# Rescheduling of the chunk loop's key units and score matmuls, and key-scale inversion done in two halves

A Trainium2 kernel in raw Bass, reviewed for correctness before it was run.

## The reference

~~~python
import numpy as np
import jax
import jax.numpy as jnp
def _softmax(x, axis=-1):
    return jax.nn.softmax(x, axis=axis)
def _gelu(x):
    return jax.nn.gelu(x, approximate=True)
def _silu(x):
    return jax.nn.silu(x)
def _sigmoid(x):
    return jax.nn.sigmoid(x)
def _layernorm(x, axis=-1, eps=1e-05):
    m = jnp.mean(x, axis=axis, keepdims=True)
    v = jnp.var(x, axis=axis, keepdims=True)
    return (x - m) / jnp.sqrt(v + eps)
def _scatter_add(tgt, idx, src, axis=0):
    return tgt.at[idx].add(src)
def _segment_sum(src, seg, n):
    return jax.ops.segment_sum(src, seg, n)
kernel_name = 'mk_decoder_postln_d1_seqx_r8_5c6ec9'
def setup_inputs(seed: int=0):
    np.random.seed(seed)
    _w = jnp.asarray
    def _rec_inputs():
        import jax
        import jax.numpy as jnp
        _rk = jax.random.key(seed)
        x = -0.0003929 + 0.9999 * jax.random.normal(jax.random.fold_in(_rk, 1), (16, 64, 256), jnp.float32)
        _lenS = 64 - jax.random.randint(jax.random.fold_in(_rk, 7), (16,), 0, max(1, 64 // 4) + 1, jnp.int32)
        _lenS2 = 64 - jax.random.randint(jax.random.fold_in(_rk, 8), (16,), 0, max(1, 64 // 4) + 1, jnp.int32)
        _ctx_1024P = jax.random.normal(jax.random.fold_in(_rk, 11), (16, 16, 128), jnp.float32)
        _ctx_1024c = jax.random.dirichlet(jax.random.fold_in(_rk, 511), 0.3 * jnp.ones((16,), jnp.float32), (16, 64))
        _ctx_1024t = jnp.einsum('bsk,bkd->bsd', _ctx_1024c, _ctx_1024P)
        _ctx_1024t = _ctx_1024t * jax.lax.rsqrt(jnp.mean(jnp.square(_ctx_1024t)) + 1e-12) * 0.953939
        ctx_1024 = 0.000227908 + 0.99994 * (_ctx_1024t + 0.3 * jax.random.normal(jax.random.fold_in(_rk, 611), (16, 64, 128), jnp.float32))
        return (x, ctx_1024)
    x, ctx_1024 = _rec_inputs()
    def _L0_attn_setup():
        import jax, jax.numpy as jnp
        import numpy as np
        EPS = 1e-06
        CHUNK = 16
        def _ln(x, g, b):
            mu = jnp.mean(x, -1, keepdims=True)
            var = jnp.var(x, -1, keepdims=True)
            xhat = (x - mu) * jax.lax.rsqrt(var + EPS)
            return g * xhat + b
        def chunk_ttt_linear(q, k, v, w, b, eta, scale=1.0):
            B, T, H, D = q.shape
            NC = T // CHUNK
            q = q * scale
            qc = q.reshape(B, NC, CHUNK, H, D).swapaxes(0, 1)
            kc = k.reshape(B, NC, CHUNK, H, D).swapaxes(0, 1)
            vc = v.reshape(B, NC, CHUNK, H, D).swapaxes(0, 1)
            ec = eta.reshape(B, NC, CHUNK, H).swapaxes(0, 1)
            tri = jnp.tril(jnp.ones((CHUNK, CHUNK), bool))
            S0 = jnp.zeros((B, H, D, D), q.dtype)
            def step(S, inp):
                qi, ki, vi, ei = inp
                kh = jnp.einsum('bchd,bhde->bche', ki, S)
                target = vi - ki
                mu = jnp.mean(kh, -1, keepdims=True)
                rstd = jax.lax.rsqrt(jnp.var(kh, -1, keepdims=True) + EPS)
                kh_hat = (kh - mu) * rstd
                g = w * kh_hat + b - target
                gw = g * w
                v_new = (gw - jnp.mean(gw, -1, keepdims=True) - kh_hat * jnp.mean(gw * kh_hat, -1, keepdims=True)) * rstd
                A = jnp.einsum('bchd,bshd->bhcs', qi, ki)
                A = jnp.where(tri, A, 0.0) * jnp.transpose(ei, (0, 2, 1))[:, :, None, :]
                qh = jnp.einsum('bchd,bhde->bche', qi, S) - jnp.einsum('bhcs,bshe->bche', A, v_new)
                o = qi + _ln(qh, w, b)
                S = S - jnp.einsum('bchd,bche->bhde', ki * ei[..., None], v_new)
                return (S, o)
            S_fin, o = jax.lax.scan(step, S0, (qc, kc, vc, ec))
            o = o.swapaxes(0, 1).reshape(B, T, H, D)
            return (o, S_fin)
        key = jax.random.key(seed)
        ks = jax.random.split(key, 11)
        B, T, D, H = (2, 512, 256, 16)
        Dh = D // H
        std = 0.02
        x = jax.random.normal(ks[0], (B, T, D), jnp.float32)
        Wq = jax.random.normal(ks[1], (D, D), jnp.float32) * std
        Wk = jax.random.normal(ks[2], (D, D), jnp.float32) * std
        Wv = jax.random.normal(ks[3], (D, D), jnp.float32) * std
        Wo = jax.random.normal(ks[4], (D, D), jnp.float32) * std
        Wbeta = jax.random.normal(ks[5], (D, H), jnp.float32) * std
        ln_w = 1.0 + jax.random.normal(ks[6], (H, Dh), jnp.float32) * std
        ln_b = jax.random.normal(ks[7], (H, Dh), jnp.float32) * std
        Wg1 = jax.random.normal(ks[8], (D, Dh), jnp.float32) * std
        Wg2 = jax.random.normal(ks[9], (Dh, D), jnp.float32) * std
        norm_w = 1.0 + jax.random.normal(ks[10], (D,), jnp.float32) * std
        return dict(x=x, Wq=Wq, Wk=Wk, Wv=Wv, Wo=Wo, Wbeta=Wbeta, ln_w=ln_w, ln_b=ln_b, Wg1=Wg1, Wg2=Wg2, norm_w=norm_w)
    _L0_attn_all = _L0_attn_setup()
    _L0_attn_in = {k: v for k, v in _L0_attn_all.items() if k in ('Wq', 'Wk', 'Wv', 'Wo', 'Wbeta', 'ln_w', 'ln_b', 'Wg1', 'Wg2', 'norm_w')}
    del _L0_attn_all
    def _L0_xattn_setup():
        import jax, jax.numpy as jnp
        import numpy as np
        EPS = 1e-05
        def rmsnorm(x, g, eps=EPS):
            var = jnp.mean(jnp.square(x), axis=-1, keepdims=True)
            return x * jax.lax.rsqrt(var + eps) * g
        key = jax.random.key(seed)
        ks = jax.random.split(key, 8)
        B, Sq, Skv = (2, 512, 64)
        dim, cdim, H, D = (256, 128, 16, 128)
        inner = H * D
        s = lambda f: 1.0 / np.sqrt(f)
        return {'hidden_states': jax.random.normal(ks[0], (B, Sq, dim), jnp.float32), 'encoder_hidden_states': jax.random.normal(ks[1], (B, Skv, cdim), jnp.float32), 'Wq': jax.random.normal(ks[2], (dim, inner), jnp.float32) * s(dim), 'Wk': jax.random.normal(ks[3], (cdim, inner), jnp.float32) * s(cdim), 'Wv': jax.random.normal(ks[4], (cdim, inner), jnp.float32) * s(cdim), 'Wo': jax.random.normal(ks[5], (inner, dim), jnp.float32) * s(inner), 'gq': jnp.ones((D,), jnp.float32), 'gk': jnp.ones((D,), jnp.float32)}
    _L0_xattn_all = _L0_xattn_setup()
    _L0_xattn_in = {k: v for k, v in _L0_xattn_all.items() if k in ('Wq', 'Wk', 'Wv', 'Wo', 'gq', 'gk')}
    del _L0_xattn_all
    def _L0_ffn_setup():
        import jax, jax.numpy as jnp
        import numpy as np
        QMAX = 127.0
        EPS = 1e-08
        def _quant_dequant(v, axis):
            scale = jnp.max(jnp.abs(v), axis=axis, keepdims=True) / QMAX
            scale = jnp.maximum(scale, EPS)
            q = jnp.clip(jnp.round(v / scale), -QMAX, QMAX)
            return q * scale
        def _ste(v, axis):
            return v + jax.lax.stop_gradient(_quant_dequant(v, axis) - v)
        key = jax.random.key(seed)
        k1, k2, k3 = jax.random.split(key, 3)
        H, I = (256, 704)
        x = jax.random.normal(k1, (4, 256, H), dtype=jnp.float32)
        w_gate_up = jax.random.normal(k2, (2 * I, H), dtype=jnp.float32) * H ** (-0.5)
        w_down = jax.random.normal(k3, (H, I), dtype=jnp.float32) * I ** (-0.5)
        return {'x': x, 'w_gate_up': w_gate_up, 'w_down': w_down}
    _L0_ffn_all = _L0_ffn_setup()
    _L0_ffn_in = {k: v for k, v in _L0_ffn_all.items() if k in ('w_gate_up', 'w_down')}
    del _L0_ffn_all
    return {'x': x, 'ctx_1024': ctx_1024, 'L0_attn_Wq': _L0_attn_in['Wq'], 'L0_attn_Wk': _L0_attn_in['Wk'], 'L0_attn_Wv': _L0_attn_in['Wv'], 'L0_attn_Wo': _L0_attn_in['Wo'], 'L0_attn_Wbeta': _L0_attn_in['Wbeta'], 'L0_attn_ln_w': _L0_attn_in['ln_w'], 'L0_attn_ln_b': _L0_attn_in['ln_b'], 'L0_attn_Wg1': _L0_attn_in['Wg1'], 'L0_attn_Wg2': _L0_attn_in['Wg2'], 'L0_attn_norm_w': _L0_attn_in['norm_w'], 'L0_xattn_Wq': _L0_xattn_in['Wq'], 'L0_xattn_Wk': _L0_xattn_in['Wk'], 'L0_xattn_Wv': _L0_xattn_in['Wv'], 'L0_xattn_Wo': _L0_xattn_in['Wo'], 'L0_xattn_gq': _L0_xattn_in['gq'], 'L0_xattn_gk': _L0_xattn_in['gk'], 'L0_ffn_w_gate_up': _L0_ffn_in['w_gate_up'], 'L0_ffn_w_down': _L0_ffn_in['w_down']}
def reference(x, ctx_1024, L0_attn_Wq, L0_attn_Wk, L0_attn_Wv, L0_attn_Wo, L0_attn_Wbeta, L0_attn_ln_w, L0_attn_ln_b, L0_attn_Wg1, L0_attn_Wg2, L0_attn_norm_w, L0_xattn_Wq, L0_xattn_Wk, L0_xattn_Wv, L0_xattn_Wo, L0_xattn_gq, L0_xattn_gk, L0_ffn_w_gate_up, L0_ffn_w_down):
    import jax
    import jax.numpy as jnp
    def _L0_attn_ref(x, Wq, Wk, Wv, Wo, Wbeta, ln_w, ln_b, Wg1, Wg2, norm_w):
        import jax, jax.numpy as jnp
        import numpy as np
        EPS = 1e-06
        CHUNK = 16
        def _ln(x, g, b):
            mu = jnp.mean(x, -1, keepdims=True)
            var = jnp.var(x, -1, keepdims=True)
            xhat = (x - mu) * jax.lax.rsqrt(var + EPS)
            return g * xhat + b
        def chunk_ttt_linear(q, k, v, w, b, eta, scale=1.0):
            B, T, H, D = q.shape
            NC = T // CHUNK
            q = q * scale
            qc = q.reshape(B, NC, CHUNK, H, D).swapaxes(0, 1)
            kc = k.reshape(B, NC, CHUNK, H, D).swapaxes(0, 1)
            vc = v.reshape(B, NC, CHUNK, H, D).swapaxes(0, 1)
            ec = eta.reshape(B, NC, CHUNK, H).swapaxes(0, 1)
            tri = jnp.tril(jnp.ones((CHUNK, CHUNK), bool))
            S0 = jnp.zeros((B, H, D, D), q.dtype)
            def step(S, inp):
                qi, ki, vi, ei = inp
                kh = jnp.einsum('bchd,bhde->bche', ki, S)
                target = vi - ki
                mu = jnp.mean(kh, -1, keepdims=True)
                rstd = jax.lax.rsqrt(jnp.var(kh, -1, keepdims=True) + EPS)
                kh_hat = (kh - mu) * rstd
                g = w * kh_hat + b - target
                gw = g * w
                v_new = (gw - jnp.mean(gw, -1, keepdims=True) - kh_hat * jnp.mean(gw * kh_hat, -1, keepdims=True)) * rstd
                A = jnp.einsum('bchd,bshd->bhcs', qi, ki)
                A = jnp.where(tri, A, 0.0) * jnp.transpose(ei, (0, 2, 1))[:, :, None, :]
                qh = jnp.einsum('bchd,bhde->bche', qi, S) - jnp.einsum('bhcs,bshe->bche', A, v_new)
                o = qi + _ln(qh, w, b)
                S = S - jnp.einsum('bchd,bche->bhde', ki * ei[..., None], v_new)
                return (S, o)
            S_fin, o = jax.lax.scan(step, S0, (qc, kc, vc, ec))
            o = o.swapaxes(0, 1).reshape(B, T, H, D)
            return (o, S_fin)
        B, T, D = x.shape
        H, Dh = ln_w.shape
        q = jax.nn.silu(x @ Wq).reshape(B, T, H, Dh)
        k = (x @ Wk).reshape(B, T, H, Dh)
        k = k * jax.lax.rsqrt(jnp.sum(k * k, -1, keepdims=True) + EPS)
        v = (x @ Wv).reshape(B, T, H, Dh)
        beta = jax.nn.sigmoid(x @ Wbeta) * 2.0
        o, _ = chunk_ttt_linear(q, k, v, ln_w, ln_b, beta, 1.0)
        gate = x @ Wg1 @ Wg2
        og = o * jax.nn.sigmoid(gate.reshape(B, T, H, Dh))
        og = og * jax.lax.rsqrt(jnp.mean(og * og, -1, keepdims=True) + EPS)
        o = og.reshape(B, T, D) * norm_w
        return o @ Wo
    def _L0_xattn_ref(hidden_states, encoder_hidden_states, Wq, Wk, Wv, Wo, gq, gk):
        import jax, jax.numpy as jnp
        import numpy as np
        EPS = 1e-05
        def rmsnorm(x, g, eps=EPS):
            var = jnp.mean(jnp.square(x), axis=-1, keepdims=True)
            return x * jax.lax.rsqrt(var + eps) * g
        B, Sq, _ = hidden_states.shape
        Skv = encoder_hidden_states.shape[1]
        D = gq.shape[0]
        H = Wq.shape[1] // D
        scale = 1.0 / np.sqrt(D)
        q = (hidden_states @ Wq).reshape(B, Sq, H, D)
        k = (encoder_hidden_states @ Wk).reshape(B, Skv, H, D)
        v = (encoder_hidden_states @ Wv).reshape(B, Skv, H, D)
        q = rmsnorm(q, gq)
        k = rmsnorm(k, gk)
        scores = jnp.einsum('bqhd,bkhd->bhqk', q, k) * scale
        attn = jax.nn.softmax(scores, axis=-1)
        out = jnp.einsum('bhqk,bkhd->bqhd', attn, v)
        out = out.reshape(B, Sq, H * D)
        return out @ Wo
    def _L0_ffn_ref(x, w_gate_up, w_down):
        import jax, jax.numpy as jnp
        import numpy as np
        QMAX = 127.0
        EPS = 1e-08
        def _quant_dequant(v, axis):
            scale = jnp.max(jnp.abs(v), axis=axis, keepdims=True) / QMAX
            scale = jnp.maximum(scale, EPS)
            q = jnp.clip(jnp.round(v / scale), -QMAX, QMAX)
            return q * scale
        def _ste(v, axis):
            return v + jax.lax.stop_gradient(_quant_dequant(v, axis) - v)
        I = w_down.shape[1]
        xq = _ste(x, axis=-1)
        w1q = _ste(w_gate_up, axis=-1)
        gate_up = jnp.einsum('bsh,oh->bso', xq, w1q)
        gate, up = (gate_up[..., :I], gate_up[..., I:])
        h = jax.nn.silu(gate) * up
        hq = _ste(h, axis=-1)
        w2q = _ste(w_down, axis=-1)
        return jnp.einsum('bsi,oi->bso', hq, w2q)
    x = _layernorm(x + _L0_attn_ref(x, L0_attn_Wq, L0_attn_Wk, L0_attn_Wv, L0_attn_Wo, L0_attn_Wbeta, L0_attn_ln_w, L0_attn_ln_b, L0_attn_Wg1, L0_attn_Wg2, L0_attn_norm_w), axis=-1)
    x = _layernorm(x + _L0_xattn_ref(x, ctx_1024, L0_xattn_Wq, L0_xattn_Wk, L0_xattn_Wv, L0_xattn_Wo, L0_xattn_gq, L0_xattn_gk), axis=-1)
    x = _layernorm(x + _L0_ffn_ref(x, L0_ffn_w_gate_up, L0_ffn_w_down), axis=-1)
    return x
_drawn_inputs = setup_inputs
def setup_inputs(seed=0):
    import zlib
    import numpy as np
    out = dict(_drawn_inputs(seed))
    spreads = {'L0_xattn_gq': (1.0, 0.2), 'L0_xattn_gk': (1.0, 0.2)}
    factors = {'L0_attn_ln_w': 3.101,
     'L0_attn_Wg1': 5.004,
     'L0_attn_Wg2': 5.013,
     'L0_attn_norm_w': 11.493}
    for name, (base, spread) in spreads.items():
        noise = np.random.default_rng([zlib.crc32(name.encode()), seed]).standard_normal(out[name].shape)
        drawn = base * np.exp(spread * noise) if base else spread * noise
        out[name] = jnp.asarray(drawn.astype(out[name].dtype))
    for name, factor in factors.items():
        out[name] = (out[name] * factor).astype(out[name].dtype)
    return out
~~~

## The kernel before

This version passed the check below.

Parts that the change does not touch are left out, as marked.

~~~python
from contextlib import ExitStack
import concourse.bass as bass
from concourse import mybir
F32 = mybir.dt.float32
BF16 = mybir.dt.bfloat16
ALU = mybir.AluOpType
ACT = mybir.ActivationFunctionType
AX = mybir.AxisListType
P = 128
B, T, D = 16, 64, 256
H, DH, C = 16, 16, 16
NCH = T // C
KT = D // P
XH, XD, CD = 16, 128, 128
FF = 704
NT = B * T // P
CW = KT * B * C
G = KT * B
NW1 = 2 * FF // P
NK2 = (FF + P - 1) // P
FFL = FF - (NK2 - 1) * P
FP = FF // 2
ROUND = 12582912.0
TTT_EPS, RMS_EPS, LN_EPS, Q_EPS = 1e-6, 1e-5, 1e-5, 1e-8
BANK = 512
GW = 2 * C + 32
NKU = 2 * XH
LT = NT - 1
KEY_PLACES = [(1, 2), (2, 2, 1, 1, 2, 1), (2, 2, 1, 1, 2, 1), (2, 3, 3, 3)]
def decoder_block(nc, x, ctx_in, Wq, Wk, Wv, Wo, Wbeta, ln_w, ln_b, Wg1, Wg2, norm_w,
                  XWq, XWk, XWv, XWo, gq, gk, w1_in, w2_in, out):
    stack = ExitStack()
    with stack:
        slab_words = 53200
        stack.enter_context(nc.sbuf_tensor("slab", [P, slab_words], F32))
        base = nc.sbuf_base - slab_words * 4
        cursor = [0]
        at_of = {}
        def place(name, words, dtype=F32, parts=P, over=None):
            n = words if dtype == F32 else words * 2
            if over:
                at_of[name] = at_of[over]
                return nc.alloc_sbuf_tensor_at(name, [parts, n], dtype, offset=base + at_of[over] * 4)
            at_of[name] = cursor[0]
            t = nc.alloc_sbuf_tensor_at(name, [parts, n], dtype, offset=base + cursor[0] * 4)
            cursor[0] += (words + 7) // 8 * 8
            assert cursor[0] <= slab_words, (name, cursor[0])
            return t
        ident = place("ident", P)
        ident_b = place("ident_b", P // 2, BF16)
        ones = place("ones", P)
        mask_h = place("mask_h", 32)
        tri = place("tri", C)
        eps_t = place("eps_t", 8)
        mhalf = place("mhalf", 16)
# ... lines 56 to 92 left out
        onehot = place("onehot", 64)
        kinv = place("kinv", P)
        idt_at = at_of["kinv"] - at_of["kq"]
        kqi = place("kqi", 2 * idt_at, over="kq")
        kq, idt = kqi[:, 0:NCH * G * 2 * C], kqi[:, idt_at:idt_at + 32]
# ... lines 98 to 176 left out
        ps = stack.enter_context(nc.psum_tensor("ps", [P, 8 * BANK], F32))
        def bank(n, w=BANK, at=0):
            return ps[:, n * BANK + at:n * BANK + at + w]
        kroot = nc.dram_tensor("kroot", [2, B // 2, XH, T], F32).ap()
        kscale = nc.dram_tensor("kscale", [B, XH * T], F32).ap()
        sems = {}
        def sem(name):
            if name not in sems:
                sems[name] = stack.enter_context(nc.semaphore(name))
# ... lines 186 to 205 left out
        EARLY = (slice(0, 2), slice(2, NT))
# ... lines 207 to 216 left out
        for n in range(4):
            job("xt", n, by="act" if n % 2 == 0 else "dve")
        for half in range(2):
            for hh in range(KT):
# ... lines 221 to 290 left out
        def context_of(i):
            return cxp if i < LT else qt
        block = stack.enter_context(nc.Block())
        @block.sync
        def _(sp):
            def load(dst, src, name):
                sp.dma_start(dst, src).then_inc(sem("ld_" + name), 16)
            def load_x():
                flat = x.rearrange("b t d -> (b t) d")
# ... lines 300 to 308 left out
            for j in range(4):
                src = ln_w.rearrange("h e -> (h e)").rearrange("(o a j w) -> o j a w", o=1, j=4, w=32)[:, j]
                load(wR[32 * j:32 * j + 32, :].rearrange("p (a w) -> p a w", w=32), src.broadcast_to([32, KT, 32]), "vec")
            for n, v in enumerate((ln_w, ln_b)):
                for k in range(KT):
                    load(wb[:, KT * n + k:KT * n + k + 1], v.rearrange("h e -> (h e)").rearrange("(k p o) -> k p o", p=P, o=1)[k], "vec")
            load(w2n[:, :].rearrange("p (k n) -> p k n", n=FF), w2_in.rearrange("(k p) n -> p k n", p=P), "w2")
            for half in range(2):
                load(ctx2[half * T:(half + 1) * T, :].rearrange("p (b c) -> p b c", c=CD), ctx_in.rearrange("b s c -> s b c"), "ctx")
            load(xwv[:, :], XWv, "xwv")
            load(xwo[:, :].rearrange("p (h n) -> p h n", n=D), XWo.rearrange("(h p) n -> p h n", p=XD), "xwo")
            load(xwk[:, :], XWk, "xwk")
            load(gks[:, 0:1], gk.rearrange("(p o) -> p o", o=1), "gain")
            for k in range(KT):
                load(nwc[:, k:k + 1], norm_w.rearrange("(k p o) -> k p o", p=P, o=1)[k], "nw")
            load(gqs[:, 0:1], gq.rearrange("(p o) -> p o", o=1), "gain")
            load(wo[:, :].rearrange("p (k n) -> p k n", k=KT), Wo.rearrange("(k p) n -> p k n", p=P), "wo")
            def roots_to_rows(half):
                sp.wait_ge(sem("k_rooted"), 1)
                for odd in range(2):
                    at = 64 * half + 32 * odd
                    sp.dma_start(kroot[half].rearrange("b (r o) t -> o r b t", o=2)[odd],
                                 krow[at:at + XH // 2, :].rearrange("p (b t) -> p b t", t=T)).then_inc(sem("k_rows_out"), 16)
                sp.wait_ge(sem("k_rows_out"), 32 * (half + 1))
                sp.dma_start(kinv[:, half * T:(half + 1) * T], kroot[half].rearrange("b h t -> (b h) t")).then_inc(sem("k_roots_in"), 16)
            def scales_out(half):
                sp.wait_ge(sem("k_inverted"), 1)
                sp.dma_start(kscale[half * B // 2:(half + 1) * B // 2, :].rearrange("b (h t) -> (b h) t", t=T),
                             kinv[:, half * T:(half + 1) * T]).then_inc(sem("k_scales_out"), 16)
            def scale_rows(i):
                sp.wait_ge(sem("k_scales_out"), 16 * (i // 4 + 1))
                if i >= 2:
                    sp.wait_ge(sem("s_read"), i - 1)
                for b2 in range(2):
                    sp.dma_start(rkb[b2 * T:(b2 + 1) * T, (i % 2) * XH * T:(i % 2 + 1) * XH * T],
                                 kscale[2 * i + b2:2 * i + b2 + 1, :].broadcast_to([T, XH * T])).then_inc(sem("ld_rkb%d" % (i % 2)), 16)
            def load_xwq(qn):
                load(xwq[qn][:, :].rearrange("p (k n) -> p k n", k=KT),
                     XWq[:, qn * BANK:(qn + 1) * BANK].rearrange("(k p) n -> p k n", p=P), "xwq%d" % qn)
            sp.wait_ge(sem("mg_done"), 2 * 2)
            load_xwq(0)
            load_x()
            sp.wait_ge(sem("og_ready"), 2)
            load_xwq(1)
            load_xwq(2)
            sp.wait_ge(sem("mg_done"), 2 * NCH)
            load_xwq(3)
            roots_to_rows(0)
            roots_to_rows(1)
            sp.wait_ge(sem("k_summed"), NKU)
            scales_out(0)
            scale_rows(0)
            for half in range(2):
# ... lines 362 to 365 left out
            for i in range(NT + 3):
                if i >= 3:
                    t = i - 3
                    sp.wait_ge(sem("x3_ready"), t + 1)
                    sp.dma_start(o[t * P:(t + 1) * P, :], x3[:, (t % 2) * D:(t % 2 + 1) * D]).then_inc(sem("stored%d" % (t % 2)), 16)
                if i + 2 < NT:
                    scale_rows(i + 2)
            sp.wait_ge(sem("stored0"), 16 * (NT // 2))
            sp.wait_ge(sem("stored1"), 16 * (NT // 2))
        @block.tensor
        def _(pe):
# ... lines 377 to 386 left out
            def tiles(h):
                for g in range(h * B, (h + 1) * B):
                    for j in range(4):
                        yield g, j, slice(32 * j, 32 * j + 32)
            def scores_ttt(c, h):
                if h == 0:
                    pe.wait_ge(sem("kb_ready"), 2 * (c + 1))
# ... lines 394 to 403 left out
            def state_products(c, h):
# ... lines 405 to 407 left out
                for g, j, part in tiles(h):
                    col = (c * G + g) * 2 * C
                    if c < NCH - 1:
                        out, moving = ps[part, g * GW:(g + 1) * GW], with_identity(part, col)
                    else:
                        out, moving = ps[part, g * GW:g * GW + 2 * C], kq[part, col:col + 2 * C]
                    last = mm(out, st[part, g * 32:(g + 1) * 32], moving, start=g % (BANK // GW) == 0, stop=False,
                              skip_group_check=True)
                last.then_inc(sem("kh_done"), 1)
            def own_terms(c, h):
                pe.wait_ge(sem("at_ready"), c + 1)
                pe.wait_ge(sem("kbr_ready"), c + 1)
                pe.wait_ge(sem("ub_ready"), 4 * (2 * c + h + 1))
                w = C + 32 if c < NCH - 1 else C
                for g, j, part in tiles(h):
                    last = mm(ps[part, g * GW + C:g * GW + C + w], ub[part, g * 32:(g + 1) * 32],
# ... lines 424 to 480 left out
            wait(emptied_by(max(n for n in range(len(jobs)) if job_banks[n] == 4)))
            scores_ttt(0, 0)
            pe.wait_ge(sem("diag_ready"), 1)
            for n in range(3):
# ... lines 485 to 487 left out
                done(last)
            scores_ttt(0, 1)
            pe.wait_ge(sem("w1q_ready"), 1)
            for n in range(4):
                k, part = n // 2, n % 2
                bk = open_job("w1t", n)
                o = bank(bk).bitcast(BF16)
                lo, hi = (0, 6) if part == 0 else (6, NW1)
                for t in range(lo, hi):
                    last = nc.tensor.transpose(o[:, (t - lo) * P:(t - lo + 1) * P], w1q[:, t * D + k * P:t * D + (k + 1) * P], ident_b[:, :])
# ... lines 498 to 500 left out
            for n in range(8):
# ... lines 502 to 506 left out
                if n == 3:
                    scores_ttt(1, 0)
            scores_ttt(1, 1)
            wait(emptied_by(index_of[("s1", (2,))]))
            pe.wait_ge(sem("diag_ready"), 2)
# ... lines 512 to 516 left out
            for n in range(2):
                bk = open_job("w2t", n)
                o = bank(bk).bitcast(BF16)
                for t in range(3):
                    k = n * 3 + t
                    w = P if k < NK2 - 1 else FFL
                    for r in range(KT):
                        last = nc.tensor.transpose(o[0:w, (t * KT + r) * P:(t * KT + r + 1) * P],
                                                   w2q[:, r * FF + k * P:r * FF + k * P + w], ident_b[:, :])
                done(last)
            def warm(bk, n):
                for _ in range(n):
                    mm(bank(bk), ident_b[:, :], w1t[:, 0:BANK], start=True, stop=True)
# ... lines 530 to 534 left out
                mm(bank(5)[rows, :], onehot[:, at:at + 32], ksq[n % 4][:, :], start=h < 2, stop=h >= XH - 2).then_inc(sem("k_summed"), 1)
            def key_unit(n):
                if n == 0:
                    pe.wait_ge(sem("ld_xwk"), 16)
                if n < NKU:
                    half, h = unit_of(n)
                    if n >= 2:
                        pe.wait_ge(sem("key_emptied"), n - 1)
                    mm(bank(6 + n % 2), xwk[:, h * XD:(h + 1) * XD], ctxt[:, half * BANK:(half + 1) * BANK], start=True, stop=True)\
                        .then_inc(sem("key_done"), 1)
                if n >= 4 and n % 4 == 0:
                    for m in range(n - 4, n):
                        key_sum(m)
            for by in ("act", "dve"):
                pe.wait_ge(sem("prep_" + by), sum(1 for j in jobs if j[2] == by))
            units = iter(range(NKU + 1))
            def keys(n):
                for _ in range(n):
                    key_unit(next(units))
            keys(KEY_PLACES[0][0])
            own_terms(0, 1)
            keys(KEY_PLACES[0][1])
            for c in range(1, NCH):
                places = iter(KEY_PLACES[c])
                state_products(c, 0)
                keys(next(places))
                state_products(c, 1)
                keys(next(places))
                if c < NCH - 1:
                    scores_ttt(c + 1, 0)
                    keys(next(places))
                own_terms(c, 0)
                if c < NCH - 1:
                    keys(next(places))
                    scores_ttt(c + 1, 1)
                keys(next(places))
                own_terms(c, 1)
                for n in places:
                    keys(n)
            key_unit(next(units))
            def open_turn(kind, i, n=0):
                at = turn_of[(kind, i, n)]
                bk = turn_banks[at]
                same = [m for m in range(at) if turn_banks[m] == bk]
                if same:
                    wait(turn_emptied(*turns[same[-1]][:3]))
                elif bk < 2:
                    pe.wait_ge(sem("q_copied"), 4 * NT)
                    pe.wait_ge(sem("q_squared"), 4 * NT)
                elif bk < 6:
                    pe.wait_ge(sem("s_read"), NT)
                return bk
            def turn_done(ins):
                ins.then_inc(sem("turn_done"), 1)
            def q_quarter(i, qn):
                n = 4 * i + qn
                if qn == 0:
                    pe.wait_ge(sem("tp_evac"), tp_of[("x1t", i, 0)] + 1)
                if i == 0:
                    pe.wait_ge(sem("ld_xwq%d" % qn), 16)
                if n >= 2:
                    pe.wait_ge(sem("q_copied"), n - 1)
                    pe.wait_ge(sem("q_squared"), n - 1)
                for t in range(4):
                    for k in range(KT):
# ... lines 600 to 678 left out
            def h_transpose(i):
                pe.wait_ge(sem("hq_ready"), i + 1)
                bk = open_tp("hqt", i, 0)
                o = bank(bk).bitcast(BF16)
                for k in range(NK2):
                    w = P if k < NK2 - 1 else FFL
                    last = nc.tensor.transpose(o[0:w, k * P:(k + 1) * P], hq[:, k * P:k * P + w], ident_b[:, :])
                last.then_inc(sem("tp_done"), 1)
            def ffn_down(i):
                pe.wait_ge(sem("tp_evac"), tp_of[("hqt", i, 0)] + 1)
                bk = open_turn("down", i)
                for k in range(NK2):
                    w = P if k < NK2 - 1 else FFL
                    last = mm(bank(bk, D), hqt[0:w, k * P:(k + 1) * P], w2t[0:w, k * D:(k + 1) * D], start=k == 0, stop=k == NK2 - 1)
                turn_done(last)
            def ttt_out(i):
                pe.wait_ge(sem("o_feat"), NCH if i < 2 else NCH + 1)
                bk = open_turn("wo", i)
                for k in range(KT):
                    last = mm(bank(bk, D), ogt[:, k * B * T + i * P:k * B * T + (i + 1) * P], wo[:, k * D:(k + 1) * D],
                              start=k == 0, stop=k == KT - 1)
                turn_done(last)
            def x1_transpose(i):
                pe.wait_ge(sem("x1_ready"), i + 1)
                bk = open_tp("x1t", i, 0)
                for k in range(KT):
                    last = nc.tensor.transpose(bank(bk, P, k * P), xn[:, i * D + k * P:i * D + (k + 1) * P], ident[:, :])
                last.then_inc(sem("tp_done"), 1)
            warm(4, 8)
            pe.wait_ge(sem("o_feat"), NCH)
            pe.wait_ge(sem("wo_scaled"), KT)
            pe.wait_ge(sem("key_emptied"), NKU)
            pe.wait_ge(sem("k_rooted"), 1)
            for i, cur, prev, last2, last3, nxt, nxt2 in pipeline():
                if cur:
                    q_quarter(i, 0)
                    q_quarter(i, 1)
                if last3:
                    h_transpose(i - 3)
                if cur:
                    q_quarter(i, 2)
                if i == 1:
                    square_sums(i, 0)
                    q_quarter(i, 3)
                if nxt2:
                    ttt_out(i + 2)
                if i == -1:
                    warm(4, 5)
                if prev:
                    p_transpose(i - 1)
                if last3:
                    ffn_down(i - 3)
                if cur and i != 1:
                    square_sums(i, 0)
                if prev:
# ... lines 734 to 759 left out
                if i == -1:
                    warm(4, 5)
                if prev:
                    attention_out(i - 1, range(8, XH))
# ... lines 764 to 796 left out
            attention_out(LT, range(10, XH))
            warm(6, 12)
            x_transpose_q(LT)
            warm(6, 2)
            gate_up(LT, (0, 2))
            h_transpose(LT - 1)
            gate_up(LT, (1, 3))
            ffn_down(LT - 1)
            warm(6, 12)
            h_transpose(LT)
            warm(6, 4)
            ffn_down(LT)
        @block.scalar
        def _(act):
            A = nc.scalar.activation
# ... lines 812 to 886 left out
            for n in range(4):
                bk = job_at("w1t", n)
                k, part = n // 2, n % 2
                lo, hi = (0, 6) if part == 0 else (6, NW1)
                emptied(A(w1t[:, (k * NW1 + lo) * P:(k * NW1 + hi) * P], bank(bk).bitcast(BF16)[:, 0:(hi - lo) * P], ACT.Copy))
            k_blocks(1)
# ... lines 893 to 906 left out
            def key_unit(n):
                if n < NKU:
# ... lines 909 to 914 left out
                    A(o, bank(6 + n % 2).rearrange("p (i t) -> p i t", t=P), ACT.Copy, scale=gks[:, 1:2]).then_inc(sem("key_emptied"), 1)
                else:
                    act.wait_ge(sem("k_summed"), NKU)
                    A(krow[:, :], bank(5), ACT.Sqrt, bias=eps_t[:, 1:2], scale=1.0 / XD).then_inc(sem("k_rooted"), 1)
# ... lines 919 to 921 left out
            def state_root(c, h):
                own = slice(h * B, (h + 1) * B)
                root_of(vs[:, own], sdc[:, own], "vs_ready", 2 * (c - 1) + h + 1, "sd_ready")
            def output_square(c):
                act.wait_ge(sem("qh_read"), 2 * c + 2)
                A(osq[:, :], qhR[:, :], ACT.Square).then_inc(sem("o_squared"), 1)
            def gated_square(c):
                act.wait_ge(sem("og_ready"), c + 1)
                A(osq[:, :], oR[:, :], ACT.Square).then_inc(sem("o_squared"), 1)
            def output_root(n):
                root_of(ovs[:, :], osd[:, :], "ovs_ready", n, "osd_ready")
            def last_root(n):
                part = EARLY[n // 2]
                act.wait_ge(sem("last_sums"), n + 1)
                A(sums_of(sdc, part), sums_of(vs, part), ACT.Sqrt, bias=eps_t[:, 0:1], scale=1.0 / DH).then_inc(sem("last_sd"), 1)
            units = iter(range(NKU + 1))
            def keys(n):
                for _ in range(n):
                    key_unit(next(units))
            keys(KEY_PLACES[0][0])
            A(eps_t[:, 2:3], eps_t[:, 1:2], ACT.Sqrt)
            keys(KEY_PLACES[0][1])
            for c in range(1, NCH):
                places = KEY_PLACES[c]
                state_root(c, 0)
                if c >= 2:
                    output_root(2 * c - 2)
                output_square(c - 1)
                keys(places[0])
                if c < NCH - 1:
                    k_blocks(c + 1)
                keys(places[1])
                output_root(2 * c - 1)
                state_root(c, 1)
                for n in places[2:-2]:
                    keys(n)
                keys(places[-2])
                gated_square(c - 1)
                if c < NCH - 1:
                    keys(places[-1])
            last_root(0)
            output_root(2 * NCH - 2)
            keys(1)
            last_root(1)
            keys(places[-1] - 1)
            key_unit(next(units))
            last_root(2)
            def turn(kind, i, n=0):
                at = turn_of[(kind, i, n)]
                act.wait_ge(sem("turn_done"), at + 1)
                return turn_banks[at]
            def freed(ins):
                ins.then_inc(sem("turn_act"), 1)
            def q_copy(i, qn):
                n = 4 * i + qn
                act.wait_ge(sem("q_done"), n + 1)
                if qn == 0 and i >= 1:
                    act.wait_ge(sem("sc_done"), i)
                A(qt[:, qn * BANK:(qn + 1) * BANK], bank(n % 2), ACT.Copy).then_inc(sem("q_copied"), 1)
            def q_square(i, qn):
                n = 4 * i + qn
                if n >= 2:
                    j, half = divmod(n // 2 - 1, 2)
                    act.wait_ge(sem("tp_done"), tp_of[("qsum", j, half)] + 1)
                A(qsq[:, (n % 2) * BANK:(n % 2 + 1) * BANK], bank(n % 2), ACT.Square).then_inc(sem("q_squared"), 1)
            def q_quarter(i, qn):
                q_copy(i, qn)
                q_square(i, qn)
            def tp_out(kind, i, n=0):
# ... lines 991 to 995 left out
                elif kind == "qss":
                    if i >= 1:
                        act.wait_ge(sem("rq_ready"), i)
                    if 1 <= i < LT:
                        ins = A(qraw_ss[:, :], src[:, 0:XH], ACT.Copy)
                    else:
                        ins = A(qraw_ss[:, :], src[:, 0:XH], ACT.Sqrt, bias=eps_t[:, 1:2], scale=1.0 / XD)
                elif kind == "pt":
# ... lines 1004 to 1006 left out
                elif kind == "hqt":
                    o = src.bitcast(BF16)
                    A(hqt[:, 0:(NK2 - 1) * P], o[:, 0:(NK2 - 1) * P], ACT.Copy)
                    ins = A(hqt[0:FFL, (NK2 - 1) * P:NK2 * P], o[0:FFL, (NK2 - 1) * P:NK2 * P], ACT.Copy)
                else:
                    if i >= 2:
                        act.wait_ge(sem("q_done"), 4 * (i - 2) + 4)
# ... lines 1014 to 1120 left out
        def _(dve):
            V = nc.vector
# ... lines 1123 to 1134 left out
            def weights_scale(name):
# ... lines 1136 to 1138 left out
                step(V.tensor_scalar(wsc[:, at], winv[:, at], 1.0 / 127.0, Q_EPS, ALU.mult, ALU.max))
                V.reciprocal(winv[:, at], wsc[:, at]).then_inc(sem(name + "_scale"), 1)
            def weights_rounded(name):
                src, n, w, q, at = ffn_weights[name]
# ... lines 1143 to 1175 left out
            dve.wait_ge(sem("k_root"), 1)
            step(V.reciprocal(ss[:, :], sd[:, :]))
            V.tensor_tensor(groups(kR[:, :], DH), groups(kR[:, :], DH), spread(ss[:, :], NCH * G, DH), ALU.mult)\
                .then_inc(sem("k_rows"), 1)
# ... lines 1180 to 1189 left out
            def p_rows(c):
# ... lines 1191 to 1194 left out
                dve.wait_ge(sem("p_feat"), KT * (c + 1))
                own = slice(c * CW, (c + 1) * CW)
                V.transpose(pR[:, own], qbR[:, own]).then_inc(sem("p_rows"), 1)
            p_rows(0)
            ak_g = groups(ak[:, :], C + 32)
            def kb_rows(c):
# ... lines 1201 to 1205 left out
                V.transpose(ak_g[:, :, C:C + 32], groups(kb[:, :], 32)).then_inc(sem("kbr_ready"), 1)
            def a_masked(c):
                dve.wait_ge(sem("a_done"), 2 * (c + 1))
                m = tri[:, :].rearrange("p (o s) -> p o s", o=1).broadcast_to([P, G, C])
# ... lines 1210 to 1221 left out
            def chain(c, h):
# ... lines 1223 to 1230 left out
                dve.wait_ge(sem("sd_ready"), 2 * (c - 1) + h + 1)
                step(V.reciprocal(r, half(sdc, h, B)))
                step(V.tensor_tensor(groups(x, DH), groups(half(khR, h), DH), spread(r, B, DH), ALU.mult))
                step(V.tensor_tensor(groups(gw, 32), groups(x, 32), half_feature(w2R, h), ALU.mult))
# ... lines 1235 to 1247 left out
            def ub_part(h, m, odd):
                o = half(ub, h, CW).rearrange("p (m o h e) -> p o h m e", o=2, h=2, e=DH)[:, odd, m]
                src = half(uR if m == odd else us_, h).rearrange("p (m h e) -> p h m e", h=2, e=DH)[:, m]
                V.tensor_scalar(o, src, mask_of(m), None, ALU.mult).then_inc(sem("ub_ready"), 1)
            def u_blocks(c, h):
# ... lines 1253 to 1292 left out
            def after_own_terms(c, h):
                dve.wait_ge(sem("mg_done"), 2 * c + h + 1)
                V.transpose(half_of(qhR, h, C), half_bank(h, C, 2 * C)).then_inc(sem("qh_read"), 1)
                if c < NCH - 1:
                    own = slice(h * CW, (h + 1) * CW)
                    dve.wait_ge(sem("qh_read"), 2 * c + h + 1)
                    V.transpose(groups(st[:, own], 32), half_bank(h, 2 * C, GW)).then_inc(sem("s_ready"), 1)
            def output_sums(n):
                dve.wait_ge(sem("o_squared"), n)
                V.tensor_reduce(ovs[:, :], groups(osq[:, :], DH), AX.X, ALU.add).then_inc(sem("ovs_ready"), 1)
            def output_inverse(n):
                dve.wait_ge(sem("osd_ready"), n)
                V.reciprocal(ors[:, :], osd[:, :]).then_inc(sem("ors_ready"), 1)
                dve.wait_ge(sem("ors_ready"), n)
            def mean_square(x):
                step(V.tensor_tensor(osq[:, :], x, x, ALU.mult))
                V.tensor_reduce(ovs[:, :], groups(osq[:, :], DH), AX.X, ALU.add).then_inc(sem("ovs_ready"), 1)
            def out_normed():
                step(V.tensor_tensor(groups(oR[:, :], DH), groups(qhR[:, :], DH), spread(ors[:, :], G, DH), ALU.mult))
            def out_gated(c):
                own = slice(c * CW, (c + 1) * CW)
                dve.wait_ge(sem("out_terms"), 2)
                step(V.tensor_tensor(oR[:, :], oR[:, :], sgR[:, own], ALU.mult))
                V.tensor_tensor(oR[:, :], oR[:, :], qbR[:, own], ALU.add).then_inc(sem("og_ready"), 1)
                dve.wait_ge(sem("og_ready"), c + 1)
            def out_c(c):
                step(V.tensor_tensor(groups(oR[:, :], DH), groups(oR[:, :], DH), spread(ors[:, :], G, DH), ALU.mult))
                o = ogt[:, :].rearrange("p (a b c s) -> p c a b s", a=KT, b=B, c=NCH)[:, c]
                V.transpose(o, oR[:, :]).then_inc(sem("o_feat"), 1)
            def key_scales():
                dve.wait_ge(sem("k_roots_in"), 32)
                V.reciprocal(kinv[:, :], kinv[:, :]).then_inc(sem("k_inverted"), 1)
            kb_rows(0)
            weights_rounded("w2")
            a_masked(0)
            first_chains()
            for c in range(1, NCH):
                p_rows(c)
            output_terms()
            after_own_terms(0, 0)
            gate_terms()
            after_own_terms(0, 1)
            for c in range(1, NCH):
                if c == 1:
                    kb_rows(c)
                    a_masked(c)
                state_read(c, 0)
                if c >= 2:
                    kb_rows(c)
                    a_masked(c)
                    output_inverse(2 * c - 2)
                    out_c(c - 2)
                chain(c, 0)
                state_read(c, 1)
                output_sums(2 * c - 1)
                output_inverse(2 * c - 1)
                chain(c, 1)
                out_normed()
                after_own_terms(c, 0)
                out_gated(c - 1)
                after_own_terms(c, 1)
                if c < NCH - 1:
                    output_sums(2 * c)
            def last_square(src, n):
                part = EARLY[n // 2]
                x = of_tiles(src, DH, part)
                step(V.tensor_tensor(of_tiles(xh, DH, part), x, x, ALU.mult))
                V.tensor_reduce(sums_of(vs, part), of_tiles(xh, DH, part), AX.X, ALU.add).then_inc(sem("last_sums"), 1)
            def last_scale(src, n):
                part = EARLY[n // 2]
                dve.wait_ge(sem("last_sd"), n + 1)
                step(V.reciprocal(sums_of(rs, part), sums_of(sdc, part)))
                r = sums_of(rs, part)
                r = r.rearrange("p a (g o) -> p a g o", o=1).broadcast_to([P, KT, r.shape[2], DH])
                step(V.tensor_tensor(of_tiles(sup, DH, part), of_tiles(src, DH, part), r, ALU.mult))
            def last_gate(n):
                part, own = EARLY[n // 2], slice((NCH - 1) * CW, NCH * CW)
                o = of_tiles(sup, 32, part)
                dve.wait_ge(sem("out_terms"), 2)
                step(V.tensor_tensor(o, o, of_tiles(sgR[:, own], 32, part), ALU.mult))
                step(V.tensor_tensor(o, o, of_tiles(qbR[:, own], 32, part), ALU.add))
            def last_out(n):
                part = EARLY[n // 2]
# ... lines 1376 to 1400 left out
            def first_inverse(i):
                dve.wait_ge(sem("sd_first"), i + 1)
                V.reciprocal(rstd[:, 0:1], rstd[:, 1:2]).then_inc(sem("rstd_ready"), 1)
            def norm_apply(dst, src):
                dve.wait_ge(sem("rstd_ready"), norms[0])
# ... lines 1406 to 1408 left out
            def rounded(dst, src, scale_to, col=0):
                step(V.tensor_scalar(scale_to, am[:, col:col + 1], 1.0 / 127.0, Q_EPS, ALU.mult, ALU.max))
                step(V.reciprocal(inv[:, col:col + 1], scale_to))
                step(V.tensor_scalar(dst[0], src, inv[:, col:col + 1], ROUND, ALU.mult, ALU.add))
                return V.tensor_scalar(dst[1], dst[0], ROUND, None, ALU.subtract)
# ... lines 1414 to 1458 left out
            def scores_normed(i):
                z = z_of(i)
                dve.wait_ge(sem("tp_evac"), tp_of[("qss", i, 0)] + 1)
                V.reciprocal(rq[:, :], qraw_ss[:, :]).then_inc(sem("rq_ready"), 1)
                dve.wait_ge(sem("s_shifted"), i + 1)
                dve.wait_ge(sem("rq_ready"), i + 1)
                V.tensor_tensor(groups(z, T), groups(z, T), spread(rq[:, :], XH, T), ALU.mult).then_inc(sem("z_ready"), 1)
            def p_sums(i):
                dve.wait_ge(sem("e_ready"), i + 1)
                step(V.tensor_reduce(sm[:, :], groups(z_of(i), T), AX.X, ALU.add))
                V.reciprocal(rsm[:, :], sm[:, :]).then_inc(sem("rsm_ready"), 1)
            def p_normed(i):
                z = z_of(i)
                dve.wait_ge(sem("rsm_ready"), i + 1)
                V.tensor_tensor(groups(z, T), groups(z, T), spread(rsm[:, :], XH, T), ALU.mult).then_inc(sem("p_ready"), 1)
            def y_stats(t):
                bk = turn("y", t)
                freed(V.tensor_tensor(rr[:, :], bank(bk, D), xn[:, t * D:(t + 1) * D], ALU.add), "y", t)
                norm_stats(rr[:, :])
            def x2_of(t):
                return x2[:, (t % 3) * D:(t % 3 + 1) * D]
            def x2_apply(t):
                step(norm_apply(x2_of(t), rr[:, :]))
            def x2_rounded(t):
                if t >= 1:
                    dve.wait_ge(sem("tp_done"), tp_of[("xqt", t - 1, 0)] + 1)
                quantise((qf[:, :], xq[:, :]), x2_of(t), sx_of(t)).then_inc(sem("xq_ready"), 1)
            dve.wait_ge(sem("ld_x"), 32)
            for i, cur, prev, last2, last3, nxt, nxt2 in pipeline():
                if i == 0:
                    last_scale(qhR, 2)
                    last_gate(2)
                    last_square(sup, 3)
                    last_scale(sup, 3)
                    last_out(2)
                    key_scales()
                if nxt2:
                    bk = turn("wo", i + 2)
                    freed(V.tensor_tensor(rw[:, :], bank(bk, D), xn[:, (i + 2) * D:(i + 3) * D], ALU.add), "wo", i + 2)
                if last3:
                    down_out(i - 3)
                    x3_out(i - 3)
                if nxt2:
                    norm_stats(rw[:, :])
                    if i < 0:
                        first_inverse(i + 2)
                    norm_apply(xn[:, (i + 2) * D:(i + 3) * D], rw[:, :]).then_inc(sem("x1_ready"), 1)
                    dve.wait_ge(sem("x1_ready"), i + 3)
                if last2:
                    for n in range(2):
                        gate_out(i - 2, n)
                        up_out(i - 2, n)
                if cur:
                    scores_out(i)
                    if i == 0:
                        scores_normed(i)
                if last2:
                    gated_up(i - 2)
                    quantise((gs[:, :], hq[:, :]), us[:, :], sh_of(i - 2)).then_inc(sem("hq_ready"), 1)
                if cur:
                    p_sums(i)
                    if i == 0:
# ... lines 1521 to 1570 left out
        def _(pool):
            GP = nc.gpsimd
# ... lines 1573 to 1648 left out
_INS = ['x', 'ctx_1024', 'L0_attn_Wq', 'L0_attn_Wk', 'L0_attn_Wv', 'L0_attn_Wo', 'L0_attn_Wbeta', 'L0_attn_ln_w', 'L0_attn_ln_b',
        'L0_attn_Wg1', 'L0_attn_Wg2', 'L0_attn_norm_w', 'L0_xattn_Wq', 'L0_xattn_Wk', 'L0_xattn_Wv', 'L0_xattn_Wo',
        'L0_xattn_gq', 'L0_xattn_gk', 'L0_ffn_w_gate_up', 'L0_ffn_w_down']
_OUTS = [((B, T, D), 'float32')]
def kernel(**inputs):
# ... lines 1654 to 1659 left out
    for name in _INS:
        a = _np.ascontiguousarray(inputs[name])
        arrays[f"in_{name}_dram"] = a
        args.append(nc.dram_tensor(f"in_{name}_dram", a.shape, _mybir.dt.from_np(a.dtype), kind="ExternalInput").ap())
    for i, (shape, dtype) in enumerate(_OUTS):
        dt = _mybir.dt.from_np(_np.dtype(dtype))
        args.append(nc.dram_tensor(f"out_{i}_dram", shape, dt, kind="ExternalOutput").ap())
# ... lines 1667 to 1671 left out
~~~

## The change

The change evens out the work between engines in the recurrent chunk loop. The second half of the scores of chunks 2 and 3 moves behind that chunk's first state products, the key units are redistributed to match, and DVE applies the mask after it finishes the older output chunk. The inversion of the key roots is split in two, so the first half of the scales can be written out and broadcast while DVE is still finishing the last output tiles. One warm-up burst on the tensor engine is shortened.

~~~diff
--- before.py
+++ after.py
@@ -25,9 +25,9 @@
 BANK = 512
 GW = 2 * C + 32
 NKU = 2 * XH
 LT = NT - 1
-KEY_PLACES = [(1, 2), (2, 2, 1, 1, 2, 1), (2, 2, 1, 1, 2, 1), (2, 3, 3, 3)]
+KEY_PLACES = [(1, 2), (1, 2, 2, 1, 3), (1, 1, 2, 1, 4), (1, 2, 2, 3, 3)]
 def decoder_block(nc, x, ctx_in, Wq, Wk, Wv, Wo, Wbeta, ln_w, ln_b, Wg1, Wg2, norm_w,
                   XWq, XWk, XWv, XWo, gq, gk, w1_in, w2_in, out):
     stack = ExitStack()
     with stack:
@@ -331,9 +331,9 @@
                                  krow[at:at + XH // 2, :].rearrange("p (b t) -> p b t", t=T)).then_inc(sem("k_rows_out"), 16)
                 sp.wait_ge(sem("k_rows_out"), 32 * (half + 1))
                 sp.dma_start(kinv[:, half * T:(half + 1) * T], kroot[half].rearrange("b h t -> (b h) t")).then_inc(sem("k_roots_in"), 16)
             def scales_out(half):
-                sp.wait_ge(sem("k_inverted"), 1)
+                sp.wait_ge(sem("k_inverted"), half + 1)
                 sp.dma_start(kscale[half * B // 2:(half + 1) * B // 2, :].rearrange("b (h t) -> (b h) t", t=T),
                              kinv[:, half * T:(half + 1) * T]).then_inc(sem("k_scales_out"), 16)
             def scale_rows(i):
                 sp.wait_ge(sem("k_scales_out"), 16 * (i // 4 + 1))
@@ -557,21 +557,20 @@
             for c in range(1, NCH):
                 places = iter(KEY_PLACES[c])
                 state_products(c, 0)
                 keys(next(places))
+                if c >= 2:
+                    scores_ttt(c, 1)
+                keys(next(places))
                 state_products(c, 1)
                 keys(next(places))
                 if c < NCH - 1:
                     scores_ttt(c + 1, 0)
                     keys(next(places))
                 own_terms(c, 0)
-                if c < NCH - 1:
-                    keys(next(places))
-                    scores_ttt(c + 1, 1)
                 keys(next(places))
                 own_terms(c, 1)
-                for n in places:
-                    keys(n)
+            keys(next(places))
             key_unit(next(units))
             def open_turn(kind, i, n=0):
                 at = turn_of[(kind, i, n)]
                 bk = turn_banks[at]
@@ -703,9 +702,9 @@
                 bk = open_tp("x1t", i, 0)
                 for k in range(KT):
                     last = nc.tensor.transpose(bank(bk, P, k * P), xn[:, i * D + k * P:i * D + (k + 1) * P], ident[:, :])
                 last.then_inc(sem("tp_done"), 1)
-            warm(4, 8)
+            warm(4, 3)
             pe.wait_ge(sem("o_feat"), NCH)
             pe.wait_ge(sem("wo_scaled"), KT)
             pe.wait_ge(sem("key_emptied"), NKU)
             pe.wait_ge(sem("k_rooted"), 1)
@@ -946,20 +945,18 @@
                 state_root(c, 0)
                 if c >= 2:
                     output_root(2 * c - 2)
                 output_square(c - 1)
-                keys(places[0])
+                keys(places[0] + places[1])
                 if c < NCH - 1:
                     k_blocks(c + 1)
-                keys(places[1])
+                    keys(places[2] + places[3])
+                else:
+                    keys(places[2])
                 output_root(2 * c - 1)
                 state_root(c, 1)
-                for n in places[2:-2]:
-                    keys(n)
-                keys(places[-2])
+                keys(places[4] if c < NCH - 1 else places[3])
                 gated_square(c - 1)
-                if c < NCH - 1:
-                    keys(places[-1])
             last_root(0)
             output_root(2 * NCH - 2)
             keys(1)
             last_root(1)
@@ -1318,11 +1315,12 @@
             def out_c(c):
                 step(V.tensor_tensor(groups(oR[:, :], DH), groups(oR[:, :], DH), spread(ors[:, :], G, DH), ALU.mult))
                 o = ogt[:, :].rearrange("p (a b c s) -> p c a b s", a=KT, b=B, c=NCH)[:, c]
                 V.transpose(o, oR[:, :]).then_inc(sem("o_feat"), 1)
-            def key_scales():
-                dve.wait_ge(sem("k_roots_in"), 32)
-                V.reciprocal(kinv[:, :], kinv[:, :]).then_inc(sem("k_inverted"), 1)
+            def key_scales(half):
+                own = kinv[:, half * T:(half + 1) * T]
+                dve.wait_ge(sem("k_roots_in"), 16 * (half + 1))
+                V.reciprocal(own, own).then_inc(sem("k_inverted"), 1)
             kb_rows(0)
             weights_rounded("w2")
             a_masked(0)
             first_chains()
@@ -1338,11 +1336,11 @@
                     a_masked(c)
                 state_read(c, 0)
                 if c >= 2:
                     kb_rows(c)
-                    a_masked(c)
                     output_inverse(2 * c - 2)
                     out_c(c - 2)
+                    a_masked(c)
                 chain(c, 0)
                 state_read(c, 1)
                 output_sums(2 * c - 1)
                 output_inverse(2 * c - 1)
@@ -1485,14 +1483,15 @@
                 quantise((qf[:, :], xq[:, :]), x2_of(t), sx_of(t)).then_inc(sem("xq_ready"), 1)
             dve.wait_ge(sem("ld_x"), 32)
             for i, cur, prev, last2, last3, nxt, nxt2 in pipeline():
                 if i == 0:
+                    key_scales(0)
                     last_scale(qhR, 2)
                     last_gate(2)
                     last_square(sup, 3)
                     last_scale(sup, 3)
                     last_out(2)
-                    key_scales()
+                    key_scales(1)
                 if nxt2:
                     bk = turn("wo", i + 2)
                     freed(V.tensor_tensor(rw[:, :], bank(bk, D), xn[:, (i + 2) * D:(i + 3) * D], ALU.add), "wo", i + 2)
                 if last3:
~~~

## The check

The check is the build for the chip, then a run in the instruction-level simulator with its race detector on. The run must end, and the outputs must be finite and agree with the reference within bounds. The ways it can end:

A. it passes
B. a data race: two accesses to the same memory (SBUF, PSUM or DRAM) that nothing orders, a PSUM bank conflict among them
C. a semaphore race: a wait that different increments can meet, or an increment or clear that is not ordered with a wait and can change what the wait sees
D. deadlock or hang: instructions wait on each other for ever, whether the build finds the cycle, the simulator stops, or the run times out
E. NaN or inf turns up in an output or on the way
F. wrong values: finite, but they differ from the reference by more than the check allows
G. a read of memory that was never written or still holds another tile's data, or an access out of bounds
H. the build refuses the kernel: no space, an operand or instruction that the hardware rules do not allow, or a check of the builder such as low-precision accumulation
I. the chip stops the program with an error

## The review, before the run

**Key unit counts.** The new `KEY_PLACES` sums to 3 + 9 + 9 + 11 = 32, and the closing `key_unit` makes 33 = `NKU + 1`.
- PE takes five places for c = 1 and 2. For c = 3 it takes four, and the fifth comes after the loop through the surviving iterator.
- ACT takes 3+3+3, 2+3+4 and 3+2+3, then 1+2 and the closing unit. The totals agree.

**Deadlock in the key chain.** PE unit n needs ACT through n-2, or through n-1 when n is a multiple of 4 because of `key_sum`.
- c = 1: PE runs units 3, 4, 5, 6, 7 before `scores_ttt(2, 0)`. Unit 7 needs ACT unit 5, which ACT finishes before `k_blocks(2)`.
- c = 2: PE runs 12 to 15 before `scores_ttt(3, 0)`. Unit 15 needs ACT unit 13, which precedes `k_blocks(3)`.
- Units 8 and 16, which need 7 and 15, come after those scores. Unit 28 needs 27, and 32 needs 31. No cycle found.

**`kb` reuse.** `scores_ttt(2, 1)` now follows `state_products(2, 0)`, so `state_root` no longer proves that PE has finished with `kb`. ACT runs `keys(places[0] + places[1])` before `k_blocks(3)`. Unit 13 is issued on PE after `scores_ttt(2, 1)`, so waiting for its `key_done` covers the read. Safe.

**Scores and mask.** `a_masked(c)` waits for `a_done` at `2 * (c + 1)`, and the increments still arrive in the order (2,0), (2,1), (3,0), (3,1).
- Moving it behind `output_inverse(2c-2)` and `out_c(c-2)` adds only a wait on ACT's `output_root(2c-2)`, which precedes ACT's new keys.
- The guard on reusing the score bank is in lines left out. The old schedule needed an explicit guard there too, since `a_masked` already followed `kb_rows`.
- `own_terms` waits for `at_ready` at `c + 1`, so `warm(4, 3)` runs after the last mask read.

**`kinv` halves.** The columns are disjoint, and the arithmetic is the same reciprocal. DVE increments `k_inverted` twice in order, so `sp.wait_ge(sem("k_inverted"), half + 1)` is sound. The identity overlaid on `kinv` is dead by then, because SP has already waited for `mg_done` at `2 * NCH`.

**`k_roots_in`, the least trusted place.** Two DMAs increment this one semaphore by 16 each, one per call of `roots_to_rows`. Previously DVE waited for 32, the total, so the order of landing did not matter. Now `key_scales(0)` executes `dve.wait_ge(sem("k_roots_in"), 16 * (half + 1))`, which is 16.

SP issues the half-0 load of `kinv`. It then issues the row stores of half 1, waits for `k_rows_out` at 64, and issues the half-1 load. That wait concerns other DMAs. Nothing waits for `k_roots_in` at 16 between the two loads, so both can be in flight.

The Trainium skill's page on DMA bandwidth and descriptors says that one DMA's completions come from up to 16 engines independently. It adds that a later DMA on the same semaphore can fill the count before the earlier one has fully landed. For example, eight engines finishing both loads give 16 while half of the first load is missing. Sharing the SP queue does not cure this.

DVE would then invert `kinv[:, 0:T]` while its load is still writing it. The rest of the kernel avoids this pattern with `"stored%d"`, `"ld_rkb%d"` and `"xwq%d"`. `k_rows_out` and `k_scales_out` are different: SP waits on the first batch before issuing the next.

The `kinv` values would probably be right in a run where the loads land in order. The objection is that the wait can be met by either DMA's increments, which the race detector should report. A detector that trusts queue order would let it pass.

Chances: A 0.25, B 0.09, C 0.58, D 0.04, E 0.01, F 0.01, G 0.01, H 0.005, I 0.005.

Forecast: C

## The result

The version failed with a semaphore race.

~~~text
SemaphoreRace: DVE (I-4765) waits for semaphore $125 k_roots_in >= 16, which can be met by SP (I-214) (incremented it to 16) and also by SP (I-219) (incremented it to 32): on hardware the wait may pass after either.
~~~

## The repair

A later version passed the same check. Against the failing version:

~~~diff
--- before.py
+++ after.py
@@ -324,19 +324,19 @@
             load(gqs[:, 0:1], gq.rearrange("(p o) -> p o", o=1), "gain")
             load(wo[:, :].rearrange("p (k n) -> p k n", k=KT), Wo.rearrange("(k p) n -> p k n", p=P), "wo")
             def roots_to_rows(half):
                 sp.wait_ge(sem("k_rooted"), 1)
                 for odd in range(2):
                     at = 64 * half + 32 * odd
                     sp.dma_start(kroot[half].rearrange("b (r o) t -> o r b t", o=2)[odd],
                                  krow[at:at + XH // 2, :].rearrange("p (b t) -> p b t", t=T)).then_inc(sem("k_rows_out"), 16)
                 sp.wait_ge(sem("k_rows_out"), 32 * (half + 1))
-                sp.dma_start(kinv[:, half * T:(half + 1) * T], kroot[half].rearrange("b h t -> (b h) t")).then_inc(sem("k_roots_in"), 16)
+                sp.dma_start(kinv[:, half * T:(half + 1) * T], kroot[half].rearrange("b h t -> (b h) t")).then_inc(sem("k_roots_in%d" % half), 16)
             def scales_out(half):
                 sp.wait_ge(sem("k_inverted"), half + 1)
                 sp.dma_start(kscale[half * B // 2:(half + 1) * B // 2, :].rearrange("b (h t) -> (b h) t", t=T),
                              kinv[:, half * T:(half + 1) * T]).then_inc(sem("k_scales_out"), 16)
             def scale_rows(i):
                 sp.wait_ge(sem("k_scales_out"), 16 * (i // 4 + 1))
                 if i >= 2:
                     sp.wait_ge(sem("s_read"), i - 1)
                 for b2 in range(2):
@@ -1312,19 +1312,19 @@
                 step(V.tensor_tensor(oR[:, :], oR[:, :], sgR[:, own], ALU.mult))
                 V.tensor_tensor(oR[:, :], oR[:, :], qbR[:, own], ALU.add).then_inc(sem("og_ready"), 1)
                 dve.wait_ge(sem("og_ready"), c + 1)
             def out_c(c):
                 step(V.tensor_tensor(groups(oR[:, :], DH), groups(oR[:, :], DH), spread(ors[:, :], G, DH), ALU.mult))
                 o = ogt[:, :].rearrange("p (a b c s) -> p c a b s", a=KT, b=B, c=NCH)[:, c]
                 V.transpose(o, oR[:, :]).then_inc(sem("o_feat"), 1)
             def key_scales(half):
                 own = kinv[:, half * T:(half + 1) * T]
-                dve.wait_ge(sem("k_roots_in"), 16 * (half + 1))
+                dve.wait_ge(sem("k_roots_in%d" % half), 16)
                 V.reciprocal(own, own).then_inc(sem("k_inverted"), 1)
             kb_rows(0)
             weights_rounded("w2")
             a_masked(0)
             first_chains()
             for c in range(1, NCH):
                 p_rows(c)
             output_terms()
             after_own_terms(0, 0)
~~~

## Which parts matter

Each of these was run through the same check:

- only the part of the repair at lines 333 to 333 (from `sp.dma_start(kinv[:, half * T:(half + 1) * T], kroot[half].rearrange("`) of the failing version: deadlocked ("DeadlockException: Deadlock detected! / simulate(): machine quiescent with 25 timeline(s) still parked — deadlock: /   core 0 I-2105: parked on SemWait { wait: SyncWait { sync_type: semaphore, id: 158, ant_name: Some("o_feat"), wait_mode: sem_ge_imm, wait_value: Some(5), wait_reg: None }, receive_overhead_ns: 12 }")
- only the part of the repair at lines 1321 to 1321 (from `dve.wait_ge(sem("k_roots_in"), 16 * (half + 1))`) of the failing version: deadlocked ("DeadlockException: Deadlock detected! / simulate(): machine quiescent with 25 timeline(s) still parked — deadlock: /   core 0 I-2105: parked on SemWait { wait: SyncWait { sync_type: semaphore, id: 157, ant_name: Some("o_feat"), wait_mode: sem_ge_imm, wait_value: Some(5), wait_reg: None }, receive_overhead_ns: 12 }")

## Why

**The fault.** Both loads of `kinv` raise one semaphore. `roots_to_rows(half)` ends with `sp.dma_start(kinv[:, half * T:(half + 1) * T], ...).then_inc(sem("k_roots_in"), 16)`, and SP calls it for half 0 and then half 1. The semaphore therefore receives two increments of 16 and ends at 32.

The version before the change had one DVE wait, `dve.wait_ge(sem("k_roots_in"), 32)`. That is the total, so both loads must have landed and their order does not matter. The change replaced it with `dve.wait_ge(sem("k_roots_in"), 16 * (half + 1))`. For `key_scales(1)` this is still 32. For `key_scales(0)` it is 16, a partial count.

**How the message comes about.** Only `key_scales` waits on `k_roots_in`, and only half 0 gives the threshold 16, so I-4765 is the wait of `key_scales(0)`. In the simulated order I-214 took the count to 16 and I-219 took it to 32, so they are the half-0 and half-1 loads. The code between them fits the numbering if waits are numbered too: a wait on `k_rooted`, two stores, a wait on `k_rows_out`, then the second load.

Nothing between the two loads waits for the first to finish. `sp.wait_ge(sem("k_rows_out"), 32 * (half + 1))` waits for the row stores to `kroot`, not for a load of `kinv`. Both loads may be in flight together, and a count of 16 does not say which one supplied it. The tool states this: the wait "can be met by SP (I-214) (incremented it to 16) and also by SP (I-219) (incremented it to 32)". DVE could then start the in-place `V.reciprocal(own, own)` on columns that the half-0 load may still be writing.

**The repair.** It names the semaphore by half on both sides. The load increments `sem("k_roots_in%d" % half)`, and DVE runs `dve.wait_ge(sem("k_roots_in%d" % half), 16)`. Each semaphore now has one load and one increment of 16, so 16 is that load's full count. This cures the fault: the wait of half 0 now depends on the half-0 load alone.

**The parts.** Neither edit works alone, because they are two ends of one rename.
- With only the SP edit, DVE waits on `k_roots_in`, which nothing raises.
- With only the DVE edit, it waits on `k_roots_in0`, which nothing raises.

Both runs deadlocked, with a waiter parked on `o_feat` at 5. Since `NCH` is 4, that matches the `NCH + 1` in `ttt_out`. In DVE's code `key_scales(0)` stands before `last_out(2)` in the trip `i == 0`. DVE parked at `key_scales(0)` thus never reaches `last_out(2)`, and PE waits for a count that does not come. That `last_out` raises `o_feat` is an inference, since its end is in lines left out.

**Not part of the fault.** The new `KEY_PLACES`, the moved `scores_ttt(c, 1)`, the later `a_masked(c)`, the shorter `warm(4, 3)` and the two-step `k_inverted` wait are untouched by the repair, and the repaired version passed.

**Other cures.** Going back to a wait for 32 in both halves, or making SP wait for `k_roots_in` at 16 before the second load, should also close the race (not run). The first makes half 0 wait for the half-1 load as well, and the second makes the loads serial.

**Not settled.** The message reports an ambiguous wait. It does not show that any value was wrong in the failing run.

## On a chip

Harm on a chip is possible: the Trainium skill's page on DMA bandwidth and descriptors says that when two DMAs in flight share a semaphore, the later one's early engine completions can satisfy the wait before the first has landed, and reports stale partitions seen that way on trn2. Here some key scales of half 0 could be inverted from old bytes, or be overwritten by the raw roots after inversion. Whether DVE ever reaches the wait early enough is shown by nothing here.

## The review in hindsight

The review chose C and named the right wait. The deciding step was to ask what separates the two loads: "Nothing waits for `k_roots_in` at 16 between the two loads, so both can be in flight." It rightly set this against the old wait for the total of 32, and against `k_rows_out`, where SP waits for the first batch before issuing the next.

One supporting sentence says more than the printed lines can show: "The rest of the kernel avoids this pattern". Several names are shared by more than one load in the lines shown: `"gain"` takes `gk` and `gq`, and `"vec"`, `"nw"` and `"ctx"` each take several. Such sharing calls for waits that leave out no load that may be in flight together with a counted one, and those waits are mostly in lines left out; the versions that passed drew no report on them. The verdict did not need the claim.

## What to carry to other kernels

When a change splits one wait for a total into waits for parts, look again at every DMA that raises the semaphore. A partial count names a particular DMA if that DMA's completion was waited for, directly or through another semaphore, before the next was issued; queue order does not establish that. Otherwise wait for the total or give each DMA in flight its own semaphore, and in the second case rename the increment and the wait together, since either end alone deadlocked here.
